# A change to a kernel

A Trainium2 kernel in Tile. Each change is traced through the code before it is run; then its result is given, and at the end why.

## The inputs

From the reference program:

~~~python
kernel_name = 'mk_gnn_resnorm_d2_gnn_r8_466ef2'
~~~

The reference program's inputs, by name, type and shape:

~~~text
x: float32 [6250, 512]
src: int32 [106250]
dst: int32 [106250]
L0_gnn_W_l: float32 [512, 512]
L0_gnn_b_l: float32 [512]
L0_gnn_W_r: float32 [512, 512]
L1_gnn_W_self: float32 [512, 512]
L1_gnn_b_self: float32 [512]
L1_gnn_W_neigh: float32 [512, 512]
L1_gnn_b_neigh: float32 [512]
L1_gnn_ln_gamma: float32 [512]
L1_gnn_ln_beta: float32 [512]
~~~

## The kernel

This version passes the check below. Parts that the changes do not touch are left out, as marked.

~~~python
from contextlib import ExitStack
import concourse.bass as bass
import concourse.tile as tile
from concourse import mybir
from concourse.bass import ds
from concourse.masks import make_identity
from concourse._compat import with_exitstack
F32 = mybir.dt.float32
BF16 = mybir.dt.bfloat16
I32 = mybir.dt.int32
AF = mybir.ActivationFunctionType
ALU = mybir.AluOpType
ENG = mybir.EngineType
PSUM = bass.MemoryType.PSUM
DRAM = bass.MemoryType.DRAM
P = 128
C = 4
H = P // C
PAIR = 7
PAIR_L = 6
CHUNKS = 10
CAP = 64
EPS = 1e-5
LEAD = 0x40000000
FAR = 1.0e6
def sort_plan(width):
    full = 1
    while full < width:
        full *= 2
    blocks = width // P
    def signs(a, n, s):
        if n == P:
            return {a // P: s} if a < width else {}
        h = n // 2
        if a + h >= width:
            return signs(a, h, s)
        return {**signs(a, h, -s), **signs(a + h, h, s)}
    block_sign = signs(0, full, 1)
    merges = []
    k = 8
    while (1 << (k - 7)) <= full:
        half = 1 << (k - 8)
        neg, keep = [], []
        for a in range(0, width, 2 * half):
            both = a + half < width
            (neg if both else keep).append((a, min(half, width - a)))
            if both:
                keep.append((a + half, min(half, width - a - half)))
        steps = []
        d = half
        while d >= 1:
            pairs, rest = [], []
            for a in range(0, width, 2 * d):
                n = max(0, min(d, width - a - d))
                if n:
                    pairs.append((a, a + d, n))
                if n < d and a + n < width:
                    rest.append((a + n, min(d - n, width - a - n)))
            steps.append((d, pairs, rest))
            d //= 2
        merges.append((k, half, neg, keep, steps))
        k += 1
    return blocks, block_sign, merges
def merged(ranges):
    out = []
    for a, n in ranges:
        if out:
            s, step, c, m = out[-1]
            if m == n and (c == 1 or a == s + step * c):
                out[-1] = (s, a - s if c == 1 else step, c + 1, m)
                continue
        out.append((a, 0, 1, n))
    return out
def view(t, r):
    a, step, c, n = r
    dims = [list(t.ap[0])] + ([[step, c]] if c > 1 else []) + [[1, n]]
    return bass.AP(tensor=t.tensor, offset=t.offset + a, ap=dims)
# ... lines 78 to 94 left out
):
    nc = tc.nc
    N, D = x.shape
    E = src.shape[0]
    NK = D // P
    NB = (N + P - 1) // P
    BITS = N.bit_length()
    NONE = (1 << BITS) - 1
    M = (E + P - 1) // P
    W = (M + P - 1) // P * P
    LOOP = NONE + 1
    NP = N + P
    ctx.enter_context(tc.manual_schedule())
    const = ctx.enter_context(tc.tile_pool(name="const", bufs=1))
    dram = ctx.enter_context(tc.tile_pool(name="dram", bufs=1, space=DRAM))
    h_d = dram.tile([NP, D], F32, name="h_d")
    acc_d = dram.tile([NB * P, D + 1], F32, name="acc_d")
    iota = const.tile([P, P], F32, name="iota")
    nc.gpsimd.iota(iota, pattern=[[1, P]], base=0, channel_multiplier=0,
                   allow_small_or_imprecise_dtypes=True)
    ident = const.tile([P, P], F32, name="ident")
    make_identity(nc, ident)
    pidx = const.tile([P, 1], F32, name="pidx")
    nc.gpsimd.iota(pidx, pattern=[[0, 1]], base=0, channel_multiplier=1,
                   allow_small_or_imprecise_dtypes=True)
    slot = const.tile([P, 1], F32, name="slot")
    for c in range(C):
        nc.vector.tensor_scalar(slot[c * H:(c + 1) * H], pidx[c * H:(c + 1) * H], float(-H * c),
                                None, op0=ALU.add)
    ones = const.tile([P, P], F32, name="ones")
    nc.vector.memset(ones, 1.0)
    ones_b = const.tile([P, 1], BF16, name="ones_b")
    nc.vector.memset(ones_b, 1.0)
    eps = const.tile([P, 1], F32, name="eps")
    nc.vector.memset(eps, EPS)
    last, middle = [const.tile([P, P], F32, name=n) for n in ("last", "middle")]
    for t, row in ((last, P - 1), (middle, P // 2 - 1)):
        nc.vector.tensor_scalar(t, ones, pidx, None, op0=ALU.mult)
        nc.vector.tensor_scalar(t, t, float(row), None, op0=ALU.is_equal)
    def row_bcast(v, name):
        t = const.tile([P, D], F32, name=name)
        nc.scalar.dma_start(t, bass.AP(tensor=v.tensor, offset=v.offset, ap=[[0, P], [1, D]]))
        return t
    def load_weights(wa, wb, layer):
        pair = []
        for w, tag in ((wa, "wa"), (wb, "wb")):
            t = const.tile([P, NK, D], F32, name=f"{tag}{layer}")
            nc.scalar.dma_start(t, w.rearrange("(k p) o -> p k o", p=P))
            pair.append(t)
        return pair
    def both(o, a, b, op):
        nc.vector.scalar_tensor_tensor(o, a, 1.0, b, op0=ALU.mult, op1=op)
    blocks, block_sign, merges = sort_plan(W)
    sign0 = const.tile([P, W], F32, name="sign0")
    def make_signs(pool):
        def parity(t, n, name):
            u = pool.tile(list(t.shape), I32, name=name)
            for s in (4, 2, 1):
                nc.vector.tensor_scalar(u, t, s, None, op0=ALU.logical_shift_right)
                nc.vector.tensor_tensor(t, t, u, op=ALU.bitwise_xor)
            nc.vector.tensor_scalar(t, t, 1, None, op0=ALU.bitwise_and)
            f = u.bitcast(F32)
            nc.vector.tensor_copy(f, t)
            if n % 2:
                nc.vector.tensor_scalar(f, f, 2.0, -1.0, op0=ALU.mult, op1=ALU.add)
            else:
                nc.vector.tensor_scalar(f, f, -2.0, 1.0, op0=ALU.mult, op1=ALU.add)
            return f
        col = pool.tile([P, 1], I32, name="col")
        nc.gpsimd.iota(col, pattern=[[0, 1]], base=0, channel_multiplier=1)
        by_col = parity(col, 7, "pc")
        low = pool.tile([P, P], I32, name="low")
        nc.gpsimd.iota(low, pattern=[[1, P]], base=0, channel_multiplier=0)
        nc.vector.tensor_scalar(low, low, 1, None, op0=ALU.logical_shift_right)
        by_low = parity(low, 6, "pl")
        for b in range(blocks):
            nc.vector.tensor_scalar(sign0[:, b * P:(b + 1) * P], by_low, by_col,
                                    float(block_sign[b]), op0=ALU.mult, op1=ALU.mult)
    class Sorter:
        def __init__(self, key, val, layer, pool, ps, loops):
            self.pool, self.ps, self.layer, self.loops = pool, ps, layer, loops
            self.M = M if not loops else (E - N + P - 1) // P
            pair = self.pair = PAIR_L if loops else PAIR
            self.half = (pair + 1) // 2
            self.vis = self.half + 1
            self.NW = (2 * self.M + pair - 1) // pair
            self.Q = (self.NW + 2 * C - 1) // (2 * C) * 2
            Q = self.Q
            self.key, self.val = key, val
            self.cur = None
            self.padded = const.tile([P, 1 + W], F32, name=f"node{layer}")
            self.node = self.padded[:, 1:]
            self.idx = const.tile([P, W], I32, name=f"idx{layer}")
            self.lo = const.tile([P, C * Q + 1], F32, name=f"lo{layer}")
            self.lo_i = const.tile([1, C * Q + 1], I32, name=f"lo_i{layer}")
            self.X = 1 if loops else 0
            self.rel = const.tile([P, Q, self.X + self.vis, C], F32, name=f"rel{layer}")
            self.flag = const.tile([1, 1], I32, name=f"flag{layer}")
            if loops:
                a = (E - N - CAP - 1) // P
                self.row = pool.tile([P, M - a], F32, name="row")
                nc.gpsimd.iota(self.row, pattern=[[P, M - a]], base=a * P - (E - N) + LOOP,
                               channel_multiplier=1, allow_small_or_imprecise_dtypes=True)
                self.more = const.tile([P, 1], F32, name="more")
                self.parts = 2 + (M - a - 1) // (W // CAP // 2 * 2)
        def fresh(self):
            return self.pool.tile([P, W], F32, name="srt", bufs=2)
        def load(self):
            a = self.pool.tile([P, W], I32, name="key_i")
            b = self.pool.tile([P, W], I32, name="val_i")
            full, rem = E // P, E % P
            for t, v, fill in ((a, self.key, NONE), (b, self.val, NONE if self.loops else 0)):
                nc.vector.memset(t, fill)
                nc.sync.dma_start(t[:, :full], v[:full * P].rearrange("(p c) -> p c", p=P))
                if rem:
                    nc.sync.dma_start(t[:rem, full:full + 1],
                                      v[full * P:].rearrange("(p c) -> p c", c=1))
            if self.loops:
                same = self.pool.tile([P, W], I32, name="next_i")
                nc.vector.tensor_tensor(same, a, b, op=ALU.is_equal)
                nc.vector.tensor_scalar(same, same, 2 * BITS, None, op0=ALU.logical_shift_left)
                nc.vector.tensor_tensor(b, b, same, op=ALU.bitwise_or)
            nc.vector.tensor_scalar(a, a, BITS, LEAD, op0=ALU.logical_shift_left,
                                    op1=ALU.bitwise_or)
            nc.vector.tensor_tensor(a, a, b, op=ALU.bitwise_or)
            self.cur = self.fresh()
            nc.vector.tensor_tensor(self.cur, a.bitcast(F32), sign0, op=ALU.mult)
        def step(self, d, pairs, rest):
            old, new = self.cur, self.fresh()
            los = merged([(a, n) for a, b, n in pairs])
            his = merged([(b, n) for a, b, n in pairs])
            assert [r[1:] for r in los] == [r[1:] for r in his]
            for lo, hi in zip(los, his):
                A, B, X, Y = view(old, lo), view(old, hi), view(new, lo), view(new, hi)
                both(X, A, B, ALU.min)
                both(Y, A, B, ALU.max)
            for r in merged(rest):
                nc.vector.tensor_copy(view(new, r), view(old, r))
            self.cur = new
        def low_steps(self, k):
            d = 1 << (min(k, 7) - 1)
            while d >= 1:
                yield False, lambda d=d: self.step(
                    d, [(a, a + d, d) for a in range(0, W, 2 * d)], [])
                d //= 2
        def turn(self, neg, keep):
            p = self.ps.tile([P, 2 * D], F32, name="turn")
            for b in range(blocks):
                nc.tensor.transpose(p[:, b * P:(b + 1) * P], self.cur[:, b * P:(b + 1) * P], ident)
            new = self.fresh()
            if neg:
                for (eng, scale), ranges in ((("act", -1.0), neg), (("dve", 1.0), keep)):
                    for r in merged(ranges):
                        if eng == "act":
                            nc.scalar.mul(view(new, r), view(p, r), scale)
                        else:
                            nc.vector.tensor_copy(view(new, r), view(p, r))
            else:
                nc.scalar.copy(new[:, :D], p[:, :D])
                nc.vector.tensor_copy(new[:, D:W], p[:, D:W])
            self.cur = new
        def runs(self):
            yield False, self.load
            for k in range(1, 8):
                yield from self.low_steps(k)
                if k < 7:
                    yield False, lambda k=k: self.flip(k)
            for k, half, neg, keep, steps in merges:
                yield True, lambda neg=neg, keep=keep: self.turn(neg, keep)
                for st in steps:
                    yield False, lambda st=st: self.step(*st)
                yield True, lambda: self.turn(None, None)
                yield from self.low_steps(k)
            def end():
                self.turn(None, None)
                self.unpack()
            yield True, end
        def flip(self, k):
            v = self.cur.rearrange("p (c s) -> p c s", s=2 << k)[:, :, :1 << k]
            nc.vector.tensor_scalar(v, v, -1.0, None, op0=ALU.mult)
        def as_given(self):
            full = M - 1
            ints = []
            for i, (v, fill, skip, eng) in enumerate((
                (self.key, NONE, 0, nc.sync), (self.key, NONE, 1, nc.scalar),
                (self.val, 0, 0, nc.sync),
            )):
                t = self.pool.tile([P, blocks, P], I32, name=("key_i", "next_i", "val_i")[i])
                nc.vector.memset(t[:, full // P:, :], fill)
                a = full // P
                if a:
                    eng.dma_start(t[:, :a, :], v[skip:skip + a * P * P]
                                  .rearrange("(b p c) -> p b c", p=P, c=P))
                b = full % P
                if b:
                    eng.dma_start(t[:b, a, :], v[skip + a * P * P:skip + full * P]
                                  .rearrange("(p c) -> p c", c=P))
                r = E - full * P - skip
                if r:
                    eng.dma_start(t[b:b + 1, a, :r], v[skip + full * P:E].unsqueeze(0))
                ints.append(t)
            key, nxt, val = ints
            def columns(t, o):
                f = self.pool.tile([P, blocks, P], F32, name="srt", bufs=2)
                nc.vector.tensor_copy(f, t)
                p = self.ps.tile([P, 2 * D], F32, name="turn")
                for b in range(blocks):
                    nc.tensor.transpose(p[:, b * P:(b + 1) * P], f[:, b, :], ident)
                nc.scalar.copy(o[:, :D], p[:, :D])
                nc.vector.tensor_copy(o[:, D:W], p[:, D:W])
            columns(key, self.node)
            nc.vector.tensor_tensor(nxt, key, nxt, op=ALU.is_gt)
            worst = self.pool.tile([P, 1], F32, name="worst")
            nc.vector.tensor_reduce(worst, nxt.rearrange("p b c -> p (b c)"),
                                    axis=mybir.AxisListType.X, op=ALU.max)
            p = self.ps.tile([P, 2 * D], F32, name="turn")
            nc.tensor.matmul(p[:1, :1], worst, ones[:, :1], start=True, stop=True)
            odd = self.pool.tile([1, 2], F32, name="mixed")
            nc.vector.memset(odd, 0.0)
            nc.vector.tensor_copy(odd[:, :1], p[:1, :1])
            self.odd = odd
            return lambda: columns(val, self.idx)
        def first_rows(self):
            n = 1 + self.half
            self.idx0 = const.tile([P, C, n], I32, name="idx0")
            for c in range(C):
                a = c * (self.Q // 2 * self.pair) - 1
                k = max(0, -a)
                v = self.val[(a + k) * P:(a + n) * P]
                nc.scalar.dma_start(self.idx0[:, c, k:], v.rearrange("(t p) -> p t", p=P))
        def unpack(self):
            k = self.cur.bitcast(I32)
            nc.vector.tensor_scalar(self.idx, k, NONE, None, op0=ALU.bitwise_and)
            n = self.pool.tile([P, W], I32, name="key_i")
            nc.vector.tensor_scalar(n, k, BITS, NONE | (LOOP if self.loops else 0),
                                    op0=ALU.logical_shift_right, op1=ALU.bitwise_and)
            nc.vector.tensor_copy(self.node, n)
            if self.loops:
                nc.vector.tensor_scalar(self.idx, self.idx, N - 1, None, op0=ALU.min)
        def loops_beyond_one(self):
            row, n = self.row, self.row.shape[1]
            a = M - n
            node, before = self.node[:, a:], self.padded[:, a:]
            t = self.fresh()
            shift, loop, extra, number = t[:, :P], *(
                t[:, (3 + i) * P:(3 + i) * P + n] for i in range(3))
            nc.vector.tensor_scalar(shift, iota, pidx, 1.0, op0=ALU.subtract, op1=ALU.is_equal)
            wrap = t[:, 2 * P:3 * P]
            nc.vector.memset(wrap, 0.0)
            nc.vector.tensor_copy(wrap[:, :1], last[:, :1])
            p = self.ps.tile([P, 2 * D], F32, name="turn")
            prev = p[:, :n]
            nc.tensor.matmul(prev, shift, node[:, :n], start=True, stop=False)
            nc.tensor.matmul(prev, wrap, before[:, :n], start=False, stop=True)
            nc.vector.tensor_scalar(loop, node[:, :n], float(LOOP), None, op0=ALU.is_ge)
            nc.vector.tensor_scalar(extra, node[:, :n], float(LOOP + N), None, op0=ALU.is_lt)
            both(loop, loop, extra, ALU.mult)
            both(extra, node[:, :n], prev, ALU.is_equal)
            both(extra, extra, loop, ALU.mult)
            found = self.pool.tile([P, 2], F32, name="found")
            nc.vector.tensor_reduce(found[:, 0:1], loop, axis=mybir.AxisListType.X, op=ALU.add)
            nc.vector.tensor_reduce(found[:, 1:2], extra, axis=mybir.AxisListType.X, op=ALU.add)
            nc.tensor.matmul(p[:1, D:D + 2], ones[:, :1], found, start=True, stop=True)
            odd = self.pool.tile([1, 3], F32, name="odd")
            nc.vector.tensor_copy(odd[:, 0:2], p[:1, D:D + 2])
            nc.vector.tensor_tensor(odd[:, 0:1], odd[:, 0:1], odd[:, 1:2], op=ALU.subtract)
            nc.vector.tensor_scalar(odd[:, 0:1], odd[:, 0:1], float(N), None, op0=ALU.not_equal)
            nc.vector.tensor_scalar(odd[:, 1:2], odd[:, 1:2], float(CAP), None, op0=ALU.is_gt)
            self.odd = odd[:, 0:2]
            both(number, node[:, :n], row, ALU.subtract)
            nc.vector.tensor_scalar(extra, extra, -FAR, FAR, op0=ALU.mult, op1=ALU.add)
            both(number, number, extra, ALU.add)
            per = W // CAP // 2
            hots = self.fresh()
            def hot(m):
                k = min(per, n - m)
                v = hots[:, m // per % 2 * per * CAP:][:, :k * CAP].rearrange(
                    "p (k c) -> p k c", c=CAP)
                both(v, number[:, m:m + k].unsqueeze(2).to_broadcast([P, k, CAP]),
                     iota[:, :CAP].unsqueeze(1).to_broadcast([P, k, CAP]), ALU.is_equal)
                return v
            ready = [(m, hot(m)) for m in range(0, min(2 * per, n), per)]
            while ready:
                yield
                for m, v in ready:
                    for i in range(v.shape[1]):
                        nc.tensor.matmul(p[:CAP, D + 2:D + 3], v[:, i, :],
                                         node[:, m + i:m + i + 1],
                                         start=m + i == 0, stop=m + i == n - 1)
                m += per
                ready = [(m, hot(m)) for m in range(m, min(m + 2 * per, n), per)]
            nc.vector.memset(self.more, FAR)
            none = self.pool.tile([P, 1], F32, name="worst")
            nc.vector.tensor_scalar(none[:CAP], p[:CAP, D + 2:D + 3], float(LOOP), FAR,
                                    op0=ALU.is_lt, op1=ALU.mult)
            both(self.more[:CAP], none[:CAP], p[:CAP, D + 2:D + 3], ALU.add)
            nc.vector.tensor_scalar(self.more, self.more, float(-LOOP), None, op0=ALU.add)
        def place(self):
            lo, pad, Q, NW = self.lo, self.padded, self.Q, self.NW
            pair, half, vis = self.pair, self.half, self.vis
            mid = middle if pair % 2 else last
            nc.vector.memset(pad[:, 0:1], float(NONE))
            bad = self.fresh()[:1, :2 * NW + C + 2]
            nc.vector.memset(bad, 0.0)
            nc.vector.tensor_copy(bad[:, 2 * NW + C:], self.odd)
            ends = self.ps.tile([P, 2 * D], F32, name="turn")
            ne, no = (NW + 1) // 2, NW // 2
            for a, sel, off, n in ((0, last, 0, ne), (D // 2, mid, half, no),
                                   (D, last, pair - 1, ne - 1), (D + D // 2, last, half - 1, no)):
                nc.tensor.matmul(ends[:, a:a + n], sel, bass.AP(
                    tensor=pad.tensor, offset=pad.offset + off,
                    ap=[list(pad.ap[0]), [pair, n]]), start=True, stop=True)
            nc.vector.memset(lo, float(N))
            nc.vector.tensor_copy(view(lo, (0, 2, ne, 1)), ends[:, :ne].unsqueeze(2))
            nc.vector.tensor_copy(view(lo, (1, 2, no, 1)),
                                  ends[:, D // 2:D // 2 + no].unsqueeze(2))
            nc.vector.memset(lo[:, 0:1], 0.0)
            nc.vector.tensor_copy(self.lo_i, lo[:1, :])
            nc.vector.tensor_tensor(bad[:, :NW], lo[:1, 1:NW + 1], lo[:1, :NW], op=ALU.subtract)
            nc.vector.tensor_scalar(bad[:, :NW], bad[:, :NW], float(H), None, op0=ALU.is_gt)
            one = lo[:1, :]
            nc.vector.tensor_tensor(bad[:, NW:NW + ne - 1].unsqueeze(2),
                                    view(one, (2, 2, ne - 1, 1)),
                                    ends[:1, D:D + ne - 1].unsqueeze(2), op=ALU.is_equal)
            nc.vector.tensor_tensor(bad[:, NW + ne - 1:2 * NW - 1].unsqueeze(2),
                                    view(one, (1, 2, no, 1)),
                                    ends[:1, D + D // 2:D + D // 2 + no].unsqueeze(2),
                                    op=ALU.is_equal)
            for i, (w, e) in enumerate([(Q * c - 2, Q * c) for c in range(1, C)] + [(NW - 3, NW)]):
                t = bad[:, 2 * NW - 1 + i:2 * NW + i]
                nc.vector.tensor_tensor(t, lo[:1, e:e + 1], lo[:1, w:w + 1], op=ALU.subtract)
                nc.vector.tensor_scalar(t, t, float(H), None, op0=ALU.is_lt)
            nbad = self.pool.tile([1, 1], F32, name="nbad")
            nc.vector.tensor_reduce(nbad, bad, axis=mybir.AxisListType.X, op=ALU.add)
            nc.vector.tensor_copy(self.flag, nbad)
            for c in range(C):
                for i, off in ((0, 0), (1, half)):
                    nodes = bass.AP(tensor=pad.tensor, offset=pad.offset + pair * Q // 2 * c + off,
                                    ap=[list(pad.ap[0]), [pair, Q // 2], [1, vis]])
                    rel = self.rel.rearrange("p (q i) v c -> p q i v c", i=2)[:, :, i, self.X:, c]
                    first = view(lo, (c * Q + i, 2, Q // 2, 1))
                    nc.vector.tensor_tensor(rel, nodes, first.to_broadcast([P, Q // 2, vis]),
                                            op=ALU.subtract)
            if self.loops:
                nc.vector.tensor_scalar(
                    self.rel[:, :, 0, :], lo[:, :C * Q].rearrange("p (c q) -> p q c", c=C), -1.0,
                    self.more, op0=ALU.mult, op1=ALU.add)
    def drain(runs):
        for _, trace in runs:
            trace()
    def spread(v, nr, work):
        stats = work.tile([P, nc.vector.BN_STATS_DIM], F32, name="stats")
        nc.vector.bn_stats(stats[:nr], v)
        mv = work.tile([P, nc.vector.BN_AGGR_DIM], F32, name="mv")
        nc.vector.bn_aggr(mv[:nr], stats[:nr])
        root = work.tile([P, 1], F32, name="rstd")
        nc.scalar.activation(root[:nr], mv[:nr, 1:2], AF.Sqrt, bias=eps[:nr])
        return mv, root
    def normalize(y, v, mv, root, nr):
        nc.vector.reciprocal(root[:nr], root[:nr])
        nc.vector.tensor_scalar(y, v, mv[:nr, 0:1], root[:nr], op0=ALU.subtract, op1=ALU.mult)
    biases = {}
    def finish0(nr, po, own, some, work):
        po = po[:nr]
        nc.vector.scalar_tensor_tensor(po, biases["bl"][:nr], some[:nr], po,
                                       op0=ALU.mult, op1=ALU.add)
        v = work.tile([P, D], F32, name="v", bufs=1)
        both(v[:nr], po, own[:nr], ALU.add)
        mv, root = spread(v[:nr], nr, work)
        yield
        y = work.tile([P, D], F32, name="y")
        normalize(y[:nr], v[:nr], mv, root, nr)
        yield y
    def finish1(nr, po, own, some, work):
        po = po[:nr]
        if some is None:
            both(po, po, biases["bs + bn"][:nr], ALU.add)
        else:
            nc.vector.scalar_tensor_tensor(po, biases["bn"][:nr], some[:nr], po,
                                           op0=ALU.mult, op1=ALU.add)
            both(po, po, biases["bs"][:nr], ALU.add)
        nc.vector.scalar_tensor_tensor(po, po, 0.0, own[:nr], op0=ALU.max, op1=ALU.add)
        mv, root = spread(po, nr, work)
        yield
        normalize(po, po, mv, root, nr)
        both(po, po, biases["ga"][:nr], ALU.mult)
        both(po, po, biases["be"][:nr], ALU.add)
        y = work.tile([P, D], F32, name="y")
        both(y[:nr], po, own[:nr], ALU.add)
# ... lines 484 to 486 left out
    def inverse(deg, nr, work):
        inv = work.tile([P, 1], F32, name="inv")
        nc.vector.tensor_scalar(inv[:nr], deg, 1.0, None, op0=ALU.max)
        nc.vector.reciprocal(inv[:nr], inv[:nr])
        some = work.tile([P, 1], F32, name="some")
        nc.vector.tensor_scalar(some[:nr], deg, 1.0, None, op0=ALU.min)
        return inv, some
    def transposed(v, nr, name, work, ps):
        p = ps.tile([P, NK, P], F32, name="tp")
        for k in range(NK):
            nc.tensor.transpose(p[:, k, :nr], v[:nr, k * P:(k + 1) * P], ident[:nr, :nr])
        t = work.tile([P, NK, P], F32, name=name)
        nc.scalar.copy(t[:, :, :nr], p[:, :, :nr])
        return t
    def project(po, aT, w, nr, first, end):
        for k in range(NK):
            nc.tensor.matmul(po[:nr], aT[:, k, :nr], w[:, k, :],
                             start=first and k == 0, stop=end and k == NK - 1)
    def gathered(s, table, t, windows, idx):
        rows = rpool.tile([P, C, D], F32, name="rows", bufs=CHUNKS)
        got = {}
        for c in windows:
            m = c * (s.Q // 2 * s.pair) + t
            if 0 <= m < s.M:
                at = idx[:, m:m + 1] if idx is s.idx else idx[:, c, t + 1:t + 2]
                nc.gpsimd.indirect_dma_start(
                    out=rows[:, c, :], out_offset=None, in_=table,
                    in_offset=bass.IndirectOffsetOnAxis(ap=at, axis=0))
                got[c] = rows[:, c, :]
        return got
    def grouped(s, table, w_n, w_s, layer, finish, dest, other, chunks):
        with tc.tile_pool(name=f"g{layer}", bufs=2) as work, tc.tile_pool(
            name=f"gp{layer}", bufs=1, space=PSUM
        ) as ps:
            M, NW, Q = s.M, s.NW, s.Q
            hots, state = {}, {}
            ends = Q - 1, (NW - 1) % Q, (NW - 2) % Q
            cols = ps.tile([P, H], F32, name="cols")
            nc.vector.tensor_copy(cols, iota[:, :H])
            if s.loops:
                biases["bs + bn"] = biases["bs"]
                both(biases["bs"], biases["bs"], biases["bn"], ALU.add)
            def windows(g):
                return [c for c in range(C) if c * Q + g < NW]
            def own_tiles(g):
                return range(g // 2 * s.pair + (s.half if g % 2 else 0),
                             g // 2 * s.pair + (s.pair if g % 2 else s.half))
            def fetch(g):
                for t in ([-1] if g == 0 else []) + list(own_tiles(g)):
                    chunks[t] = gathered(s, table, t, windows(g), s.idx)
            def visit_tiles(g):
                t = own_tiles(g)
                return range(t.start - 1, t.stop)
            def match(g):
                hot = work.tile([P, (s.X + s.vis) * C, H], F32, name="hot")
                n = (s.X + len(visit_tiles(g))) * C
                both(hot[:, :n], s.rel[:, g].rearrange("p v c -> p (v c)")[:, :n].unsqueeze(2)
                     .to_broadcast([P, n, H]),
                     cols.unsqueeze(1).to_broadcast([P, n, H]), ALU.is_equal)
                hots[g] = hot
            def shrink(g):
                hb = work.tile([P, 1 + s.X, C * H], BF16, name="hotb", bufs=1)
                n = s.X + len(visit_tiles(g))
                with nc.allow_low_precision("whole numbers up to 5"):
                    nc.vector.tensor_reduce(
                        hb[:, 0, :], hots[g][:, s.X * C:n * C].rearrange(
                            "p (v c) h -> p (c h) v", c=C),
                        axis=mybir.AxisListType.X, op=ALU.add)
                if s.X:
                    nc.scalar.copy(hb[:, 1, :], hots[g][:, :C].rearrange("p c h -> p (c h)"))
                hots[g] = (hots[g], hb)
            def start(w, t):
                return nc.values_load(
                    s.lo_i[:1, w:w + 1], engines=[ENG.SP], min_val=0, max_val=t.shape[0] - H,
                    skip_runtime_bounds_check_because="the windows hold: N - H at most, or N "
                    "in a table of N + 128")
            def slots(g, beyond):
                n = H * len(windows(g))
                r = work.tile([P, 1], F32, name="r")
                for c in windows(g):
# ... lines 567 to 569 left out
                    if beyond:
                        far = work.tile([P, 1], F32, name="far")
# ... lines 572 to 577 left out
                i = work.tile([P, 1], I32, name=f"slots{beyond:d}_{g}", bufs=1)
                nc.vector.tensor_copy(i[:n], r[:n])
                return i
            def begin(g):
                n = H * len(windows(g))
                own = work.tile([P, D], F32, name="own", bufs=3)
# ... lines 584 to 594 left out
            def visits(g, some):
                if "agg" not in state[g]:
                    state[g]["agg"] = ps.tile([P, D], F32, name="agg", bufs=2)
                agg, hot = state[g]["agg"], hots[g][0]
                for v, t in list(enumerate(visit_tiles(g)))[some]:
                    for c in windows(g):
                        ts = [u for u in visit_tiles(g) if c in chunks[u]]
                        if t in ts:
                            nc.tensor.matmul(agg[H * c:H * (c + 1), :],
                                             hot[:, C * (s.X + v) + c, :],
                                             chunks[t][c], start=t == ts[0], stop=t == ts[-1])
            def count(g):
                st, hb = state[g], hots[g][1]
                nr = st["nr"]
                deg = ps.tile([P, 2], F32, name="deg")
# ... lines 610 to 616 left out
                for n in ("loops", "inv"):
                    st[n] = work.tile([P, 1], F32, name=n)
                nc.vector.tensor_scalar(st["loops"][:nr], deg[:nr, 1:2], 1.0, None, op0=ALU.add)
# ... lines 620 to 622 left out
            def average(g):
                st = state[g]
                nr = st["nr"]
                if s.loops:
                    nc.vector.scalar_tensor_tensor(st["agg"][:nr], st["own"][:nr],
                                                   st["loops"][:nr], st["agg"][:nr],
                                                   op0=ALU.mult, op1=ALU.add)
                st["mean"] = work.tile([P, D], F32, name="mean")
                nc.scalar.mul(st["mean"][:nr], st["agg"][:nr], st["inv"][:nr])
            def turn(g, v):
                st = state[g]
                st[v + "T"] = transposed(st[v], st["nr"], v + "T", work, ps)
            def dense(g, v):
                st = state[g]
                if v == "own":
                    st["po"] = ps.tile([P, D], F32, name="po", bufs=1 + layer)
                project(st["po"], st[v + "T"], w_s if v == "own" else w_n, st["nr"],
                        v == "own", v == "mean")
            def close(g):
                st = state[g]
                st["finish"] = finish(st["nr"], st["po"], st["own"], st["some"], work)
                next(st["finish"])
            def store(g):
# ... lines 646 to 654 left out
                for c in windows(g):
                    put.append(nc.sync.dma_start(dest[ds(start(c * Q + g, dest), H), :],
                                                 y[H * c:H * (c + 1)]))
                    for p in put[:-1]:
                        tc.declare_no_dep(put[-1].ins, p.ins, reason="the windows hold: H rows "
                                          "from a window end before the next part of the nodes")
            runs = list(other)
            def more(count, tensor):
                while runs and count and runs[0][0] == tensor:
                    runs.pop(0)[1]()
                    count -= 1
            match(0)
            shrink(0)
            if not chunks:
                fetch(0)
            begin(0)
            for g in range(Q + 1):
# ... lines 672 to 688 left out
                    turn(g, "own")
                    visits(g, slice(3, None))
                    count(g)
                    average(g)
                if g:
                    close(g - 1)
                more(1, True)
                if g + 1 < Q:
                    shrink(g + 1)
                more(5, False)
            store(Q - 1)
            drain(runs)
    def plain(s, table, w_n, w_s, layer, finish, dest):
        with tc.tile_pool(name=f"p{layer}", bufs=1) as work, tc.tile_pool(
            name=f"pp{layer}", bufs=1, space=PSUM
        ) as ps:
            zero = work.tile([P, D + 1], F32, name="zero")
            nc.vector.memset(zero, 0.0)
            for b in range(NB):
                nc.sync.dma_start(acc_d[b * P:(b + 1) * P, :], zero)
            tri = work.tile([P, P], F32, name="tri")
            nc.vector.tensor_scalar(tri, iota, pidx, None, op0=ALU.is_gt)
            with tc.For_i(0, M, 1) as t:
                n = work.tile([P, 1], F32, name="n")
                nc.vector.tensor_copy(n, s.node[:, ds(t, 1)])
                if s.loops:
                    loop = work.tile([P, 1], F32, name="loop")
                    nc.vector.tensor_scalar(loop, n, float(LOOP), float(-LOOP), op0=ALU.is_ge,
                                            op1=ALU.mult)
                    nc.vector.tensor_tensor(n, n, loop, op=ALU.add)
                i = work.tile([P, 1], I32, name="i")
                nc.vector.tensor_copy(i, s.idx[:, ds(t, 1)])
                rows = work.tile([P, D], F32, name="rows1")
                nc.gpsimd.indirect_dma_start(
                    out=rows, out_offset=None, in_=table,
                    in_offset=bass.IndirectOffsetOnAxis(ap=i[:, :1], axis=0))
                nb = work.tile([P, P], F32, name="nb")
                nc.vector.tensor_scalar(nb, ones, n, None, op0=ALU.mult)
                pt = ps.tile([P, P], F32, name="pt")
                nc.tensor.transpose(pt, nb, ident)
                same = work.tile([P, P], F32, name="same")
                nc.vector.tensor_scalar(same, pt, n, None, op0=ALU.is_equal)
                before = work.tile([P, P], F32, name="before")
                nc.vector.tensor_tensor(before, same, tri, op=ALU.mult)
                sums = ps.tile([P, 3 * D], F32, name="sums")
                nc.tensor.matmul(sums[:, :D], same, rows, start=True, stop=True)
                nc.tensor.matmul(sums[:, D:D + 1], same, ones[:, :1], start=True, stop=True)
                nc.tensor.matmul(sums[:, 2 * D:2 * D + 1], before, ones[:, :1],
                                 start=True, stop=True)
                a = work.tile([P, 1], F32, name="a")
# ... lines 739 to 741 left out
                ai = work.tile([P, 1], I32, name="ai")
                nc.vector.tensor_copy(ai, a)
                got = work.tile([P, D + 1], F32, name="got")
                nc.vector.memset(got, 0.0)
                nc.gpsimd.indirect_dma_start(
                    out=got, out_offset=None, in_=acc_d,
                    in_offset=bass.IndirectOffsetOnAxis(ap=ai[:, :1], axis=0),
                    bounds_check=N - 1, oob_is_err=False)
                nc.vector.tensor_tensor(got, got, sums[:, :D + 1], op=ALU.add)
                nc.gpsimd.indirect_dma_start(
                    out=acc_d, out_offset=bass.IndirectOffsetOnAxis(ap=ai[:, :1], axis=0),
                    in_=got, in_offset=None, bounds_check=N - 1, oob_is_err=False)
        with tc.tile_pool(name=f"q{layer}", bufs=1) as work, tc.tile_pool(
            name=f"qp{layer}", bufs=1, space=PSUM
        ) as ps:
            for b in range(NB):
                nr = min(P, N - b * P)
                agg = work.tile([P, D + 1], F32, name="agg")
                nc.sync.dma_start(agg, acc_d[b * P:(b + 1) * P, :])
                own = work.tile([P, D], F32, name="own")
                nc.sync.dma_start(own[:nr], table[b * P:b * P + nr, :])
                inv, some = inverse(agg[:nr, D:D + 1], nr, work)
                mean = work.tile([P, D], F32, name="mean")
                nc.scalar.mul(mean[:nr], agg[:nr, :D], inv[:nr])
                ownT = transposed(own, nr, "ownT", work, ps)
                meanT = transposed(mean, nr, "meanT", work, ps)
                po = ps.tile([P, D], F32, name="po")
                project(po, ownT, w_s, nr, True, False)
                project(po, meanT, w_n, nr, False, True)
                *_, y = finish(nr, po, own, some, work)
                nc.sync.dma_start(dest[b * P:b * P + nr, :], y[:nr])
    rpool = ctx.enter_context(tc.tile_pool(name="rows", bufs=1))
    sort_space = ExitStack()
    spool = sort_space.enter_context(tc.tile_pool(name="sort", bufs=1))
    sps = sort_space.enter_context(tc.tile_pool(name="sortp", bufs=1, space=PSUM))
    s0 = Sorter(dst, src, 0, spool, sps, False)
    s0.first_rows()
    first = {t: gathered(s0, x, t, range(C), s0.idx0) for t in range(-1, s0.half)}
    rest = s0.as_given()
    biases["bl"] = row_bcast(b_l, "bl_t")
    w0 = load_weights(w_l, w_r, 0)
    s0.place()
    rest()
    tail = spool.tile([P, H], F32, name="tail")
    nc.vector.memset(tail, 0.0)
    nc.sync.dma_start(h_d[N:, :].rearrange("p (a b) -> p a b", b=H),
                      tail.unsqueeze(1).to_broadcast([P, D // H, H]))
    w1 = load_weights(w_neigh, w_self, 1)
    for v, name in ((b_self, "bs"), (b_neigh, "bn"), (gamma, "ga"), (beta, "be")):
        biases[name] = row_bcast(v, name)
    s1 = Sorter(src, dst, 1, spool, sps, True)
    def sort_and_place(s):
        yield False, lambda: make_signs(spool)
        yield from s.runs()
        parts = s.loops_beyond_one()
        for _ in range(s.parts):
            yield True, lambda: next(parts, None)
        yield True, s.place
    f0 = nc.values_load(s0.flag[:1, :1], min_val=0, max_val=2 * s0.NW + C + 2)
    with tc.If(f0 == 0) as cmp:
        grouped(s0, x, *w0, 0, finish0, h_d, sort_and_place(s1), first)
    with cmp.Else():
        drain(sort_and_place(s1))
        drain(s0.runs())
        plain(s0, x, *w0, 0, finish0, h_d)
    sort_space.close()
    f1 = nc.values_load(s1.flag[:1, :1], min_val=0, max_val=2 * s1.NW + C + 2)
    with tc.If(f1 == 0) as cmp:
        grouped(s1, h_d, *w1, 1, finish1, out, iter(()), {})
    with cmp.Else():
        plain(s1, h_d, *w1, 1, finish1, out)
_INS = ['x', 'src', 'dst', 'L0_gnn_W_l', 'L0_gnn_b_l', 'L0_gnn_W_r', 'L1_gnn_W_self',
        'L1_gnn_b_self', 'L1_gnn_W_neigh', 'L1_gnn_b_neigh', 'L1_gnn_ln_gamma', 'L1_gnn_ln_beta']
_TRANSPOSED = {'L0_gnn_W_l', 'L0_gnn_W_r', 'L1_gnn_W_self', 'L1_gnn_W_neigh'}
def kernel(**inputs):
# ... lines 817 to 823 left out
    for name in _INS:
        a = _np.asarray(inputs[name])
        a = _np.ascontiguousarray(a.T if name in _TRANSPOSED else a)
        arrays[f"in_{name}_dram"] = a
        args.append(nc.dram_tensor(f"in_{name}_dram", a.shape, _mybir.dt.from_np(a.dtype), kind="ExternalInput").ap())
    n, d = inputs['x'].shape
    out = nc.dram_tensor("out_0_dram", (n, d), _mybir.dt.float32, kind="ExternalOutput").ap()
    with _tile.TileContext(nc) as tc:
        kernel_body(tc, *args, out)
    r = _run(nc, [arrays], core_ids=[0])
    return r.results[0]["out_0_dram"]
~~~

## The check

Each version is built for the chip and then run in the instruction-level simulator with its race detector on. The run must end, and the outputs must be finite and agree with the reference within bounds. A version can fail by a data race, a semaphore race, a deadlock, NaN or inf, wrong values, a read of memory that it has not written, or a refusal by the build. The simulator fills memory that was never written with NaN and refuses most reads of bytes that still belong to an earlier tile. Tile gives a tile its slot at its first write; tiles of one tag take their slots in the order in which the code first writes them, while other ready work may be reordered; a deadlock over slots is found when the kernel is built.

## Change 1, to the kernel above

~~~diff
--- before.py
+++ after.py
@@ -131,17 +131,20 @@
     for t, row in ((last, P - 1), (middle, P // 2 - 1)):
         nc.vector.tensor_scalar(t, ones, pidx, None, op0=ALU.mult)
         nc.vector.tensor_scalar(t, t, float(row), None, op0=ALU.is_equal)
+    biases = {}
     def row_bcast(v, name):
-        t = const.tile([P, D], F32, name=name)
-        nc.scalar.dma_start(t, bass.AP(tensor=v.tensor, offset=v.offset, ap=[[0, P], [1, D]]))
-        return t
-    def load_weights(wa, wb, layer):
-        pair = []
+        t = biases[name] = const.tile([P, D], F32, name=f"{name}_t")
+        return lambda: nc.scalar.dma_start(
+            t, bass.AP(tensor=v.tensor, offset=v.offset, ap=[[0, P], [1, D]]))
+    def weights(wa, wb, layer):
+        pair, loads = [], []
         for w, tag in ((wa, "wa"), (wb, "wb")):
             t = const.tile([P, NK, D], F32, name=f"{tag}{layer}")
-            nc.scalar.dma_start(t, w.rearrange("(k p) o -> p k o", p=P))
+            for k in range(NK):
+                loads.append(lambda t=t, w=w, k=k: nc.scalar.dma_start(
+                    t[:, k, :], w[k * P:(k + 1) * P, :]))
             pair.append(t)
-        return pair
+        return pair, loads
     def both(o, a, b, op):
         nc.vector.scalar_tensor_tensor(o, a, 1.0, b, op0=ALU.mult, op1=op)
     blocks, block_sign, merges = sort_plan(W)
@@ -171,7 +174,8 @@
             nc.vector.tensor_scalar(sign0[:, b * P:(b + 1) * P], by_low, by_col,
                                     float(block_sign[b]), op0=ALU.mult, op1=ALU.mult)
     class Sorter:
-        def __init__(self, key, val, layer, pool, ps, loops):
+        def __init__(self, key, val, layer, pool, ps, loops, source=None):
+            self.source = source
             self.pool, self.ps, self.layer, self.loops = pool, ps, layer, loops
             self.M = M if not loops else (E - N + P - 1) // P
             pair = self.pair = PAIR_L if loops else PAIR
@@ -200,6 +204,9 @@
         def fresh(self):
             return self.pool.tile([P, W], F32, name="srt", bufs=2)
         def load(self):
+            if self.source:
+                self.pack(*self.source)
+                return
             a = self.pool.tile([P, W], I32, name="key_i")
             b = self.pool.tile([P, W], I32, name="val_i")
             full, rem = E // P, E % P
@@ -209,6 +216,8 @@
                 if rem:
                     nc.sync.dma_start(t[:rem, full:full + 1],
                                       v[full * P:].rearrange("(p c) -> p c", c=1))
+            self.pack(a, b)
+        def pack(self, a, b):
             if self.loops:
                 same = self.pool.tile([P, W], I32, name="next_i")
                 nc.vector.tensor_tensor(same, a, b, op=ALU.is_equal)
@@ -277,7 +286,7 @@
             ints = []
             for i, (v, fill, skip, eng) in enumerate((
                 (self.key, NONE, 0, nc.sync), (self.key, NONE, 1, nc.scalar),
-                (self.val, 0, 0, nc.sync),
+                (self.val, NONE, 0, nc.sync),
             )):
                 t = self.pool.tile([P, blocks, P], I32, name=("key_i", "next_i", "val_i")[i])
                 nc.vector.memset(t[:, full // P:, :], fill)
@@ -294,6 +303,7 @@
                     eng.dma_start(t[b:b + 1, a, :r], v[skip + full * P:E].unsqueeze(0))
                 ints.append(t)
             key, nxt, val = ints
+            self.given = key, val
             def columns(t, o):
                 f = self.pool.tile([P, blocks, P], F32, name="srt", bufs=2)
                 nc.vector.tensor_copy(f, t)
@@ -301,7 +311,10 @@
                 for b in range(blocks):
                     nc.tensor.transpose(p[:, b * P:(b + 1) * P], f[:, b, :], ident)
                 nc.scalar.copy(o[:, :D], p[:, :D])
-                nc.vector.tensor_copy(o[:, D:W], p[:, D:W])
+                if o is self.idx:
+                    nc.vector.tensor_scalar(o[:, D:W], p[:, D:W], float(N - 1), None, op0=ALU.min)
+                else:
+                    nc.vector.tensor_copy(o[:, D:W], p[:, D:W])
             columns(key, self.node)
             nc.vector.tensor_tensor(nxt, key, nxt, op=ALU.is_gt)
             worst = self.pool.tile([P, 1], F32, name="worst")
@@ -316,12 +329,12 @@
             return lambda: columns(val, self.idx)
         def first_rows(self):
             n = 1 + self.half
-            self.idx0 = const.tile([P, C, n], I32, name="idx0")
+            self.first = const.tile([P, C, n], I32, name="first")
             for c in range(C):
                 a = c * (self.Q // 2 * self.pair) - 1
                 k = max(0, -a)
                 v = self.val[(a + k) * P:(a + n) * P]
-                nc.scalar.dma_start(self.idx0[:, c, k:], v.rearrange("(t p) -> p t", p=P))
+                nc.scalar.dma_start(self.first[:, c, k:], v.rearrange("(t p) -> p t", p=P))
         def unpack(self):
             k = self.cur.bitcast(I32)
             nc.vector.tensor_scalar(self.idx, k, NONE, None, op0=ALU.bitwise_and)
@@ -453,7 +466,6 @@
     def normalize(y, v, mv, root, nr):
         nc.vector.reciprocal(root[:nr], root[:nr])
         nc.vector.tensor_scalar(y, v, mv[:nr, 0:1], root[:nr], op0=ALU.subtract, op1=ALU.mult)
-    biases = {}
     def finish0(nr, po, own, some, work):
         po = po[:nr]
         nc.vector.scalar_tensor_tensor(po, biases["bl"][:nr], some[:nr], po,
@@ -514,7 +526,7 @@
                     in_offset=bass.IndirectOffsetOnAxis(ap=at, axis=0))
                 got[c] = rows[:, c, :]
         return got
-    def grouped(s, table, w_n, w_s, layer, finish, dest, other, chunks):
+    def grouped(s, table, w_n, w_s, layer, finish, dest, other, chunks, loads):
         with tc.tile_pool(name=f"g{layer}", bufs=2) as work, tc.tile_pool(
             name=f"gp{layer}", bufs=1, space=PSUM
         ) as ps:
@@ -692,6 +704,8 @@
                     average(g)
                 if g:
                     close(g - 1)
+                if Q // 2 <= g < Q // 2 + len(loads):
+                    loads[g - Q // 2]()
                 more(1, True)
                 if g + 1 < Q:
                     shrink(g + 1)
@@ -776,20 +790,21 @@
     sps = sort_space.enter_context(tc.tile_pool(name="sortp", bufs=1, space=PSUM))
     s0 = Sorter(dst, src, 0, spool, sps, False)
     s0.first_rows()
-    first = {t: gathered(s0, x, t, range(C), s0.idx0) for t in range(-1, s0.half)}
+    first = {t: gathered(s0, x, t, range(C), s0.first) for t in range(-1, s0.half)}
     rest = s0.as_given()
-    biases["bl"] = row_bcast(b_l, "bl_t")
-    w0 = load_weights(w_l, w_r, 0)
+    w0, loads = weights(w_l, w_r, 0)
+    for load in [row_bcast(b_l, "bl")] + loads:
+        load()
     s0.place()
     rest()
     tail = spool.tile([P, H], F32, name="tail")
     nc.vector.memset(tail, 0.0)
     nc.sync.dma_start(h_d[N:, :].rearrange("p (a b) -> p a b", b=H),
                       tail.unsqueeze(1).to_broadcast([P, D // H, H]))
-    w1 = load_weights(w_neigh, w_self, 1)
-    for v, name in ((b_self, "bs"), (b_neigh, "bn"), (gamma, "ga"), (beta, "be")):
-        biases[name] = row_bcast(v, name)
-    s1 = Sorter(src, dst, 1, spool, sps, True)
+    w1, loads = weights(w_neigh, w_self, 1)
+    loads += [row_bcast(v, name) for v, name in (
+        (b_self, "bs"), (b_neigh, "bn"), (gamma, "ga"), (beta, "be"))]
+    s1 = Sorter(src, dst, 1, spool, sps, True, s0.given[::-1])
     def sort_and_place(s):
         yield False, lambda: make_signs(spool)
         yield from s.runs()
@@ -799,15 +814,17 @@
         yield True, s.place
     f0 = nc.values_load(s0.flag[:1, :1], min_val=0, max_val=2 * s0.NW + C + 2)
     with tc.If(f0 == 0) as cmp:
-        grouped(s0, x, *w0, 0, finish0, h_d, sort_and_place(s1), first)
+        grouped(s0, x, *w0, 0, finish0, h_d, sort_and_place(s1), first, loads)
     with cmp.Else():
+        for load in loads:
+            load()
         drain(sort_and_place(s1))
         drain(s0.runs())
         plain(s0, x, *w0, 0, finish0, h_d)
     sort_space.close()
     f1 = nc.values_load(s1.flag[:1, :1], min_val=0, max_val=2 * s1.NW + C + 2)
     with tc.If(f1 == 0) as cmp:
-        grouped(s1, h_d, *w1, 1, finish1, out, iter(()), {})
+        grouped(s1, h_d, *w1, 1, finish1, out, iter(()), {}, ())
     with cmp.Else():
         plain(s1, h_d, *w1, 1, finish1, out)
 _INS = ['x', 'src', 'dst', 'L0_gnn_W_l', 'L0_gnn_b_l', 'L0_gnn_W_r', 'L1_gnn_W_self',
~~~

### Trace

1. Hunks in order.
 - `row_bcast` and `weights` now allocate const tiles and return load closures; weights load per k slice.
 - `Sorter` gains `source`.
 - `load` is split; `pack(a, b)` holds the packing, and with a source it packs tiles that already exist.
 - `as_given` fills `val_i` with NONE instead of 0 and keeps `self.given = key, val`.
 - `columns` clamps the upper part of `idx` to N - 1.
 - `idx0` is renamed `first`.
 - `biases = {}` moves earlier.
 - `grouped` takes `loads` and issues one per g from Q // 2.
 - The top level builds s1 with `s0.given[::-1]`, and the Else branch runs every load.
 Touched tags of the `sort` pool: `key_i`, `val_i`, `next_i`; that pool has `bufs=1`.

2. Biases and closures. `t = biases[name] = const.tile(...)` makes the names "bl", "bs", "bn", "ga", "be", which are keys read by `finish0`, `grouped` and the printed part of `finish1`. Does a late-bound loop variable break a load? `lambda t=t, w=w, k=k` binds each one, and in `row_bcast` t and v are locals of that call. Slice `t[:, k, :]` is [128, D], and `w[k * P:(k + 1) * P, :]` holds the same rows that the old rearrange put at k. These are HWDGE loads from the scalar queue, and Tile supplies the waits. It closes there.

3. Are all deferred loads issued? There are 2·NK + 4 of them, and the loop is `for g in range(Q + 1)`. In `loops_beyond_one`, `t[:, (3 + i) * P:(3 + i) * P + n]` with i = 2 runs beyond column 5·128 = 640, so W is at least 768 and M at least 641. Then NW is at least (1282 + 6) // 7 = 184 and Q at least (184 + 7) // 8 · 2 = 46. A D of 512 gives NK = 4 and 12 loads: g from 23 to 34, within 0..46. A smaller D has fewer. The list of layer 0 was loaded by `for load in [row_bcast(b_l, "bl")] + loads`, then `loads` is rebound to layer 1. The Else branch issues them all too. Layer 1 passes `()`, so its condition is empty. No load is lost.

4. NONE in `val_i`. The padding lies from block full // P = (M - 1) // 128, which is at least 5, hence at column 640 or later; the lowest one-copy part is `o[:, :D]`. With D at most 512 (a `po` of [P, D] fp32 is a matmul output in one 2 KiB bank), pads fall in D:W, where `min` with N - 1 clamps them. The fp32 PSUM read and the integer write to SBUF match the copy it replaces. For s1, key = src and val = dst; pads are NONE in both, just as the old `load` with `NONE if self.loops else 0`. The order of entries differs between the two layouts, yet a sort follows. Values agree so far.

5. `first_rows` writes `self.first`, and `gathered(..., s0.first)` takes the `idx[:, c, t + 1:t + 2]` branch, since it is not `s.idx`. The rename is complete.

6. Shapes in `pack`. `same`, `self.cur` and `sign0` are [128, W]; the source tiles are [128, blocks, 128]. Each lies contiguous, with blocks·128 = W elements per partition, so an element-by-element walk gives the intended pairing. Does the builder accept 2-D beside 3-D operands? Printed code elsewhere makes shapes equal (`unsqueeze(2)`, `"p v c -> p (v c)"`), which suggests a check but does not show one. This stays an open risk of a refusal; the Trainium skill does not say.

7. In-place packing. `pack` overwrites a and b. Are the raw values needed afterwards on the same path? `rest()` calls `columns(val, self.idx)` before the If, and `nxt` is computed from key before it too. The Else branch runs instead of the If branch, so at run time it sees the raw tiles; there `drain(s0.runs())` uses fresh loads, since s0 has no source. No wrong bytes at run time.

8. Slots of `key_i`, one only. First tile K0: `key` in `as_given`, before the If. Old code: its last accessors were the `columns` copy and `is_gt`, both before the If, so its slot was free when either branch asked for one. New code, in tracing order:
 - If branch: `sort_and_place(s1)` reaches `load`, which calls `self.pack(*self.source)`, reading and writing K0 as b.
 - If branch: `end` calls `unpack`, where `n = self.pool.tile([P, W], I32, name="key_i")` is K1, first written by the shift.
 - Else branch: `drain(sort_and_place(s1))` calls `pack` once more, which accesses K0 again, as b.
 - Else branch: `unpack` creates K2, then `s0.load` creates K3.

9. Can K1 obtain the slot? K1 needs K0 released. A release depends on all of a tile's accessors, and K0 now has accessors in Else, traced after K1's first write. The If contents are scheduled as a discrete unit with the Else directly after it, so the Else `pack` cannot move ahead of the If `unpack`. K1's first write waits for K0's release, the release waits for the Else accesses, and those follow the If block. That is a cycle over one slot. The fact that only one branch executes at run time does not remove the accessors from the traced dependency list.

10. Does another line break the cycle? `spool` has `bufs=1`, and `unpack` gives no `bufs` of its own, unlike `srt` with 2. `val_i` is safe: its next tile comes in the Else branch's `s0.load`, after both uses. `next_i` of `as_given` ends at `worst`, before the If; later ones are used only within their branch. `row`, accessed in both branches, has no second tile. The `first` chunks in `rows` are read only in the If branch. So `key_i` alone has a successor wedged between accessors of its predecessor.

11. Space: the names replace tiles of the same size, so growth is negligible. The parts left out of `begin`, `count`, `finish1`, `slots`, `store` and `kernel` do not bear on this tag as far as the printed lines go.

12. Weighing. The values and the deferred loads hold. Two build-time concerns remain: the 2-D/3-D operands, resting on an unseen check, and the `key_i` slot, which follows from printed lines: K0 is used in If and Else while K1 claims its only slot inside the If. The forecast is a deadlock over that slot, found during the build, with a shape refusal as the nearest alternative.

Verdict before the run: it deadlocks (chance of passing: 14 in 100).

### Result

The version deadlocked.

~~~text
DeadlockException: Deadlock detected!
Tile key_i_7428 (needed by I-7429, InstTensorScalarPtr from kernel.py::342) is waiting for a slot of tag 'key_i' (without tag= or offset=, a tile's tag is its name) of pool 'sort' (bufs=1); all of that tag's slots are held by key_i_173.
Tile rows_7615 (needed by I-7618, InstDMACopy from kernel.py::524) is waiting for a slot of tag 'rows' (without tag= or offset=, a tile's tag is its name) of pool 'rows' (bufs=10); all of that tag's slots are held by rows_111, rows_121, rows_134, rows_147, rows_160, rows_7307, rows_7434, rows_7447, rows_7460, rows_7602.
If the tiles on a line above must be live at the same time, raise bufs= for their tag or give some of them another tag.
  line 848, in kernel: with _tile.TileContext(nc) as tc:
~~~

## Trying a fix

Step 9 found this: key_i_7428 is its K1, claimed by `unpack`, and key_i_173 is K0, which the Else `pack` still needs. The rows_7615 wait likely follows behind it. `unpack` needs another slot; `next_i` has the size and no tile used in both branches.

~~~diff
--- before.py
+++ after.py
@@ -339,5 +339,5 @@
             k = self.cur.bitcast(I32)
             nc.vector.tensor_scalar(self.idx, k, NONE, None, op0=ALU.bitwise_and)
-            n = self.pool.tile([P, W], I32, name="key_i")
+            n = self.pool.tile([P, W], I32, name="next_i")
             nc.vector.tensor_scalar(n, k, BITS, NONE | (LOOP if self.loops else 0),
                                     op0=ALU.logical_shift_right, op1=ALU.bitwise_and)
~~~

In the If branch, `same` of `pack` is finished long before `unpack` asks for `next_i`, and that tile ends with the copy to `node`, before the Else branch claims the tag again. `key_i` then gets a successor only in the Else `s0.load`, after the last use of key_i_173. No space is added. The remaining risk is the mix of 2-D and 3-D operands in `pack`, which tracing accepted but the simulator has not yet run; a pass is likelier. Chance of passing: 80 in 100.

The patched version deadlocked.

~~~text
DeadlockException: Deadlock detected!
Tile key_i_10727 (needed by I-10729, InstMemset from kernel.py::214) is waiting for a slot of tag 'key_i' (without tag= or offset=, a tile's tag is its name) of pool 'sort' (bufs=1); all of that tag's slots are held by key_i_173.
If the tiles on a line above must be live at the same time, raise bufs= for their tag or give some of them another tag.
  line 848, in kernel: with _tile.TileContext(nc) as tc:
~~~

### A second try, on top of the first

The first patch cured its fault but fell short: `unpack` no longer waits, and a later claim on the same slot shows. Now key_i_10727, first written by the memset in `load` (I-10729), waits while key_i_173, the `key` of `as_given`, holds the only slot. That `load` is `s0.runs()` in the Else branch, after the Else `pack`. Since key_i_173 is used in both branches, its release likely comes only after the whole If/Else, so step 10 was wrong about `val_i` too: its next tile would stick likewise. Passing `s0.given` to s1 set this off. `load` needs two slots with no tile crossing the branches. `next_i` and one of the two `srt` slots are idle there; `pack` puts `cur` in the other, and no space is added.

~~~diff
--- before.py
+++ after.py
@@ -208,6 +208,6 @@
                 self.pack(*self.source)
                 return
-            a = self.pool.tile([P, W], I32, name="key_i")
-            b = self.pool.tile([P, W], I32, name="val_i")
+            a = self.pool.tile([P, W], I32, name="next_i")
+            b = self.pool.tile([P, W], I32, name="srt", bufs=2)
             full, rem = E // P, E % P
             for t, v, fill in ((a, self.key, NONE), (b, self.val, NONE if self.loops else 0)):
~~~

After this, `key_i` and `val_i` hold only the tiles of `as_given`, so nothing waits for them. In the Else branch s1 is done with `next_i` and `srt` before `s0.load`; `b` ends in `pack`, so the first `step` finds a free `srt` slot, and `a` ends before `unpack`. `same` is not made for s0. The risks left are an integer tile under the `srt` tag and the 2-D beside 3-D operands in `pack` at run time; both look small. Chance of passing: 83 in 100.

The patched version passed the check.

The run with both patches confirms the cause: both waits on `key_i` are gone. It cures the fault for the check; the patched version was not run on a chip. No part of the change is given up. Moving `b` was not tested alone, so "step 10 was wrong about `val_i` too" is likely, not shown. Another place to watch: `load` with `loops` and no source would let `a` hold `next_i` before `same` asks for it; no printed call does that.

## Why change 1 failed

A tile is released after all its traced accessors, whichever branch runs. The second message, read with the code, adds a rule: a tile from before the If that both branches use still held its slot after its last Else access, so a successor inside either branch waits; that the release comes after the whole If/Else is inferred. Before the change each branch made its own `key_i`, and the `as_given` tile ended before the If.

On a chip. The build stops while the instructions are being ordered, so no program exists and nothing reaches a chip.

The trace in hindsight. Steps 8 and 9 decided the first deadlock and hold. Step 10's ground for clearing `val_i`, that its next tile comes in the Else after both uses, failed for `key_i` in that very position, so it protects neither tag; no run tested `val_i` alone. For `rows`, step 10 is borne out: after the first patch that line was gone with the tag untouched. Step 6's doubt is settled for the check, since the patched version keeps the 2-D beside 3-D operands in `pack` and passed.

To carry over. When a change makes a tile from before an If be used in both the If and the Else, check whether any later tile of its tag is first written inside either branch, even after the last use in the Else; with `bufs=1` that tile waits for a release that does not come in time.
